# A change to a kernel

A Trainium2 kernel in Tile for eight cores. Each change is traced through the code before it is run; then its result is given, and at the end why.

## The inputs

From the reference program:

~~~python
kernel_name = 'mk_hybrid_d1_jaxref_r8_485be2'
~~~

The reference program's inputs, by name, type and shape, before any split over the cores:

~~~text
L0_attn_a_x: bfloat16 [16, 256, 128]
L0_attn_a_w_qkv: bfloat16 [128, 384]
L0_attn_a_w_out: bfloat16 [128, 128]
L0_attn_a_head_scales: bfloat16 [8]
L0_attn_b_Wq: bfloat16 [128, 128]
L0_attn_b_Wk: bfloat16 [128, 128]
L0_attn_b_Wv: bfloat16 [128, 128]
L0_ffn_Wr: bfloat16 [8, 128]
L0_ffn_br: bfloat16 [8]
L0_ffn_W1: bfloat16 [8, 512, 128]
L0_ffn_b1: bfloat16 [8, 512]
L0_ffn_W2: bfloat16 [8, 128, 512]
L0_ffn_b2: bfloat16 [8, 128]
L0_ffn_gamma: bfloat16 [128]
L0_ffn_beta: bfloat16 [128]
~~~

## The kernel

This version passes the check below.

~~~python
import concourse.bass as bass
from concourse import mybir
F32 = mybir.dt.float32
BF = mybir.dt.bfloat16
U32 = mybir.dt.uint32
ALU = mybir.AluOpType
ACT = mybir.ActivationFunctionType
AX = mybir.AxisListType
P = 128
LEAD = 12.0
PIN = False
def input_shard_spec():
    return {"L0_attn_a_x": (("core_a", "core_b", "hbm"), None, None)}
class Buf:
    def __init__(self, make=None, bank=False, ap=None):
        self.make, self.bank, self.ap = make, bank, ap
        self.slot = None
        self.writers, self.readers = [], []
        self.left = 0
    def __getitem__(self, k):
        return self.ap[k]
class Node:
    __slots__ = ("cost", "fn", "deps", "outs", "w", "r", "cp", "bias", "n", "end", "eng", "cols", "wait")
LAT = {"T": 0.17, "A": 0.22, "D": 0.13, "P": 0.18, "S": 1.0}
class Plan:
    def __init__(self, banks):
        self.nodes, self.banks, self.bias = [], banks, 0.0
        self.direct = None
    def op(self, cost, fn, r=(), w=(), acc=False):
        n = Node()
        n.cost, n.fn, n.w, n.r = cost, fn, w, r
        if self.direct is not None:
            self.direct(n)
            return
        n.deps, n.outs, n.bias, n.n = set(), [], self.bias, len(self.nodes)
        for t in r:
            n.deps.update(t.writers)
        for t in w:
            if acc and t.writers:
                n.deps.add(t.writers[0])
            else:
                n.deps.update(t.writers)
                n.deps.update(t.readers)
        for t in r:
            t.readers.append(n)
        for t in w:
            t.writers.append(n)
        for t in {id(t): t for t in (*r, *w)}.values():
            t.left += 1
        n.deps.discard(n)
        self.nodes.append(n)
    def order(self):
        for n in self.nodes:
            for d in n.deps:
                d.outs.append(n)
            n.wait = len(n.deps)
        for n in reversed(self.nodes):
            own = min(c / 1950.0 if e == "T" else c for e, c in n.cost.items())
            lat = max(LAT[e] for e in n.cost)
            n.cp = own + max([lat + o.cp for o in n.outs], default=0.0)
        free = {e: 0.0 for e in "TADPS"}
        ready = {e: [] for e in "TADPS"}
        avail = {}
        ticks = {}
        used = [None] * self.banks
        out = []
        def push(n):
            avail[n] = max([d.end + (LAT[d.eng] if d.eng != e0 else min(LAT[d.eng], 0.13 if d.eng != "T" else 0.0))
                            for d in n.deps for e0 in (next(iter(n.cost)),)], default=0.0)
            for e in n.cost:
                ready[e].append(n)
        for n in self.nodes:
            if n.wait == 0:
                push(n)
        now, left, running = 0.0, len(self.nodes), []
        while left:
            progress = False
            for e in "TADPS":
                if free[e] > now + 1e-9:
                    continue
                best = None
                for n in ready[e]:
                    if avail[n] > now + 1e-9:
                        continue
                    need = sum(1 for t in n.w if t.bank and t.slot is None)
                    if need > used.count(None):
                        continue
                    if best is None or n.cp + n.bias > best.cp + best.bias:
                        best = n
                if best is None:
                    continue
                n = best
                for x in n.cost:
                    ready[x].remove(n)
                for t in n.w:
                    if t.bank and t.slot is None:
                        t.slot = used.index(None)
                        used[t.slot] = t
                c = n.cost[e]
                if e == "T":
                    k = int(now / 3.41)
                    f = 1950.0 if ticks.get(k - 1, 0) >= 3060 else 1200.0
                    ticks[k] = ticks.get(k, 0) + c
                    c = c / f
                n.eng, n.end = e, now + c
                free[e] = n.end
                out.append((now, len(out), n))
                running.append(n)
                left -= 1
                progress = True
            if progress:
                continue
            nxt = min([free[e] for e in "TADPS" if free[e] > now + 1e-9] +
                      [avail[n] for e in "TADPS" for n in ready[e] if avail[n] > now + 1e-9] +
                      [n.end for n in running], default=None)
            now = max(now, nxt)
            for n in [n for n in running if n.end <= now + 1e-9]:
                running.remove(n)
                for o in n.outs:
                    o.wait -= 1
                    if o.wait == 0:
                        push(o)
                for t in {id(t): t for t in (*n.r, *n.w)}.values():
                    t.left -= 1
                    if t.left == 0 and t.bank and t.slot is not None:
                        used[t.slot] = None
        self.span = max(n.end for n in self.nodes)
        return out
def kernel(tc, ins, outs):
    nc = tc.nc
    out = outs[0]
    x_d = ins["L0_attn_a_x"]
    NB = 2
    nc.scalar.preload_act_table_set("natural_log_exp_and_others")
    with (
        tc.sbuf_pool(name="const", bufs=1) as cp,
        tc.sbuf_pool(name="work", bufs=1) as wp,
        tc.psum_pool(name="ps", bufs=1) as ps,
    ):
        plan = Plan(8)
        op = plan.op
        serial = [0]
        engines = {"T": nc.tensor, "A": nc.scalar, "D": nc.vector, "P": nc.gpsimd, "S": nc.sync}
        def sb(shape, dt, name):
            return Buf(ap=cp.tile(shape, dt, name=name))
        def rot(shape, dt, tag, bufs):
            return Buf(make=lambda: wp.tile(shape, dt, name=tag, tag=tag, bufs=bufs))
        def bank(shape, dt):
            t = Buf(bank=True)
            t.make = lambda: ps.tile(shape, dt, name="bank", tag=f"bank{t.slot}")
            return t
        def emit(n):
            for t in n.w:
                if t.ap is None:
                    t.ap = t.make()
            if PIN:
                seen = len(nc.cur_bb.bb.instructions)
            n.fn(n.eng)
            if PIN:
                pin(n.eng, seen)
        last = {}
        def pin(e, seen):
            for i in nc.cur_bb.bb.instructions[seen:]:
                if e != "S" and e in last and last[e].engine == i.engine:
                    tc.add_manual_dep(i, last[e].name,
                                      mybir.DependencyInfo(mybir.DependencyClass.NoSync, mybir.DependencyReason.DATA),
                                      reason="order")
                last[e] = i
        def pe(cols, fn, r, w, acc=False):
            op({"T": cols}, lambda e: fn(), r, w, acc)
        def dve(us, fn, r, w):
            op({"D": us}, lambda e: fn(nc.vector), r, w)
        def act(us, fn, r, w):
            op({"A": us}, lambda e: fn(nc.scalar), r, w)
        def pool(us, fn, r, w):
            op({"P": us}, lambda e: fn(nc.gpsimd), r, w)
        def dma(us, fn, r, w):
            op({"S": us}, lambda e: fn(nc.sync), r, w)
        def copy(dst, src, n, r, w, half=False):
            def go(e):
                if e == "A":
                    nc.scalar.copy(out=dst(), in_=src())
                else:
                    nc.vector.tensor_copy(out=dst(), in_=src())
            op({"A": n / 1200.0 + 0.052, "D": n / (1920.0 if half else 960.0) + 0.065}, go, r, w)
        x_bf = [sb([P, 2, P], BF, f"x_bf{b}") for b in range(NB)]
        for b in range(NB):
            nc.sync.dma_start(out=x_bf[b][:], in_=x_d[b].rearrange("(t p) d -> p t d", p=P))
        hs = sb([P, 8], BF, "hs")
        wqkv = sb([P, 384], BF, "wqkv")
        nc.scalar.dma_start(out=wqkv[:], in_=ins["L0_attn_a_w_qkv"][:, :])
        nc.scalar.dma_start(out=hs[:], in_=ins["L0_attn_a_head_scales"][:].partition_broadcast(P))
        ident = sb([P, P], BF, "ident")
        shift = sb([P, P], BF, "shift")
        nc.gpsimd.memset(ident[:], 0.0)
        nc.gpsimd.affine_select(out=ident[:], in_=ident[:], compare_op=ALU.not_equal, fill=1.0,
                                base=0, pattern=[[-1, P]], channel_multiplier=1)
        nc.gpsimd.affine_select(out=shift[:], in_=ident[:], compare_op=ALU.not_equal, fill=-1.0,
                                base=-127, pattern=[[0, P]], channel_multiplier=1)
        w1r = [sb([P, 4, 512], BF, f"w1r{h}") for h in range(2)]
        w1full = cp.tile([P, 8, 512], BF, name="w1T")
        w1T = [Buf(ap=w1full[:, e, :]) for e in range(8)]
        w2T = [sb([P, 4, 4, P], BF, f"w2T{h}") for h in range(2)]
        wr_n = sb([8, P], BF, "wr_n")
        br_n = sb([8, 1], BF, "br_n")
        b2_n = sb([8, P], BF, "b2_n")
        nc.gpsimd.dma_start(out=wr_n[:], in_=ins["L0_ffn_Wr"][:, :])
        nc.gpsimd.dma_start(out=br_n[:], in_=ins["L0_ffn_br"][:].unsqueeze(1))
        nc.gpsimd.dma_start(out=w1full[127:128, :, :], in_=ins["L0_ffn_b1"][:, :].unsqueeze(0))
        for h in range(2):
            e4 = slice(4 * h, 4 * h + 4)
            nc.sync.dma_start_transpose(out=w1r[h][:].rearrange("p e f -> p (e f)"),
                                        in_=ins["L0_ffn_W1"][e4].rearrange("e f d -> (e f) d"))
        wout = sb([P, P], BF, "wout")
        nc.scalar.dma_start(out=wout[:], in_=ins["L0_attn_a_w_out"][:, :])
        x_pr = sb([P, NB, 2, P], BF, "x_pr")
        nc.scalar.dma_start(out=x_pr[:], in_=x_d.rearrange("b (p t) d -> p b t d", t=2))
        wb_n = sb([P, 3, P], BF, "wb_n")
        for h in range(2):
            e4 = slice(4 * h, 4 * h + 4)
            nc.sync.dma_start_transpose(out=w2T[h][:].rearrange("p c e d -> p c (e d)"),
                                        in_=ins["L0_ffn_W2"][e4].rearrange("e d f -> (e d) f"))
        nc.gpsimd.dma_start(out=b2_n[:], in_=ins["L0_ffn_b2"][:, :])
        gam = sb([P, P], BF, "gam")
        bet = sb([P, P], BF, "bet")
        nc.sync.dma_start(out=bet[:], in_=ins["L0_ffn_beta"][:].partition_broadcast(P))
        for i, k in enumerate(("Wq", "Wk", "Wv")):
            nc.sync.dma_start(out=wb_n[:, i, :], in_=ins["L0_attn_b_" + k][:, :])
        nc.sync.dma_start(out=gam[:], in_=ins["L0_ffn_gamma"][:].partition_broadcast(P))
        for t, us in [(x_bf[0], 2.6), (x_bf[1], 0.7), (hs, 0.1), (wqkv, 0.4), (wr_n, 0.1), (br_n, 0.0), (wout, 0.2),
                      (x_pr, 0.4), (w1r[0], 1.8), (w1r[1], 1.8), (w2T[0], 1.8), (w2T[1], 1.8)] + \
                [(b2_n, 0.1), (bet, 0.2), (wb_n, 0.9), (gam, 0.3)]:
            op({"S": us}, lambda e: None, (), (t,))
        cmask = sb([P, P], BF, "cmask")
        eps = sb([P, 1], F32, "eps")
        dirs = sb([P, 8, 3], F32, "dirs")
        nc.vector.memset(eps[:], 1e-5)
        s3 = 1.0 / (3.0 ** 0.5)
        for j in range(3):
            dv = dirs[:].rearrange("p (a m z) j -> p a m z j", m=2, z=1 << (2 - j))
            for m in range(2):
                nc.vector.memset(dv[:, :, m, :, j], (2 * m - 1) * s3)
        nc.gpsimd.memset(cmask[:], 1.0)
        nc.gpsimd.affine_select(out=cmask[:], in_=cmask[:], compare_op=ALU.is_ge, fill=0.0,
                                base=0, pattern=[[1, P]], channel_multiplier=-1)
        va = [sb([P, 2, 8, 17], BF, f"va_{b}") for b in range(NB)]
        vb = [sb([P, 2, 16, 9], BF, f"vb_{b}") for b in range(NB)]
        ya = [[sb([P, 2, P], BF, f"ya_{b}_{l}") for l in range(2)] for b in range(NB)]
        wrep = [[sb([P, 2, 4, 32], BF, f"wrep_{b}_{l}") for l in range(2)] for b in range(NB)]
        wqa = sb([P, 2, 4, 2, 16], BF, "wqa")
        wqb = sb([P, 4, 4, 4, 8], BF, "wqb")
        nc.vector.memset(wqa[:], 0.0)
        for b in range(NB):
            nc.gpsimd.memset(va[b][:, :, :, 16:17], 1.0)
            nc.gpsimd.memset(ya[b][0][:, :, 127:128], 1.0)
        iota8 = sb([P, 2, 8], F32, "iota8")
        for e in range(8):
            nc.gpsimd.memset(iota8[:, :, e:e + 1], float(e))
        for b in range(NB):
            nc.gpsimd.memset(wrep[b][0][:], 0.0)
        nc.gpsimd.memset(wqb[:], 0.0)
        for b in range(NB):
            nc.gpsimd.memset(vb[b][:, :, :, 8:9], 1.0)
            nc.gpsimd.memset(ya[b][1][:, :, 127:128], 1.0)
            nc.gpsimd.memset(wrep[b][1][:], 0.0)
        op({"P": 3.0}, lambda e: None, (), (ident, cmask, shift))
        x1 = [sb([P, 2, P], F32, f"x1_{b}") for b in range(NB)]
        x2 = [sb([P, 2, P], F32, f"x2_{b}") for b in range(NB)]
        x3 = [sb([P, 2, P], F32, f"x3_{b}") for b in range(NB)]
        xo = [sb([P, 2, P], BF, f"xo_{b}") for b in range(NB)]
        ind = sb([P, 32], BF, "ind")
        wbT = sb([P, 3, P], BF, "wbT")
        wrT = sb([P, 2, 8], BF, "wrT")
        def prep_wqa():
            wq_v = wqkv[:, 0:128].rearrange("p (h d) -> p h d", d=16)
            pr = sb([P, 8, 3], F32, "pr")
            prs = sb([P, 8], F32, "prs")
            wq4 = wqkv[:, 0:128].rearrange("p (i v d) -> p i v d", v=2, d=16)
            pr4 = pr[:].rearrange("p (i v) d -> p i v d", v=2)
            dve(0.1, lambda v: v.tensor_tensor(out=pr[:], in0=wq_v[:, :, 0:3], in1=dirs[:], op=ALU.mult),
                (wqkv,), (pr,))
            dve(0.1, lambda v: v.tensor_reduce(out=prs[:], in_=pr[:], axis=AX.X, op=ALU.add), (pr,), (prs,))
            dve(0.1, lambda v: v.scalar_tensor_tensor(out=prs[:], in0=prs[:], scalar=4.0, in1=hs[:], op0=ALU.mult,
                                                      op1=ALU.mult), (prs, hs), (prs,))
            dve(0.1, lambda v: v.tensor_tensor(out=pr[:], in0=dirs[:], in1=prs[:].unsqueeze(2).to_broadcast([P, 8, 3]),
                                               op=ALU.mult), (prs,), (pr,))
            for v in range(2):
                pool(0.17, lambda g, v=v: g.tensor_copy(out=wqa[:, v, :, v, 3:16], in_=wq4[:, :, v, 3:16]),
                     (wqkv,), (wqa,))
            for v in range(2):
                dve(0.08, lambda d, v=v: d.tensor_tensor(out=wqa[:, v, :, v, 0:3], in0=wq4[:, :, v, 0:3],
                                                         in1=pr4[:, :, v, :], op=ALU.add), (wqkv, pr), (wqa,))
        def prep_router():
            wr_a = sb([8, P], F32, "wr_a")
            wr127 = sb([8, 1], F32, "wr127")
            wr_hl = sb([8, 2, P], BF, "wr_hl")
            pool(0.1, lambda v: v.tensor_copy(out=wr127[:], in_=wr_n[:, 127:128]), (wr_n,), (wr127,))
            pool(0.3, lambda v: v.tensor_scalar(out=wr_a[:], in0=wr_n[:], scalar1=wr127[:], scalar2=None,
                                                op0=ALU.subtract), (wr_n, wr127), (wr_a,))
            pool(0.1, lambda v: v.tensor_copy(out=wr_a[:, 127:128], in_=br_n[:]), (br_n,), (wr_a,))
            pool(0.2, lambda v: v.tensor_copy(out=wr_hl[:, 0, :], in_=wr_a[:]), (wr_a,), (wr_hl,))
            pool(0.3, lambda v: v.tensor_tensor(out=wr_hl[:, 1, :], in0=wr_a[:], in1=wr_hl[:, 0, :], op=ALU.subtract),
                 (wr_a, wr_hl), (wr_hl,))
            dve(0.2, lambda v: v.tensor_reduce(out=ind[:], in_=ident[:].rearrange("p (j e) -> p e j", j=4), axis=AX.X,
                                               op=ALU.max), (ident,), (ind,))
            pw = bank([P, 2, 8], BF)
            def go():
                for i in range(2):
                    nc.tensor.transpose(pw[:, i, :], wr_hl[:, i, :], ident[0:8, 0:8])
            pe(128, go, (wr_hl, ident), (pw,))
            dve(0.08, lambda v: v.tensor_copy(out=wrT[:], in_=pw[:]), (pw,), (wrT,))
        def prep_w1():
            for e in range(8):
                pb = bank([P, 512], F32)
                pe(512, lambda e=e, pb=pb: nc.tensor.matmul(pb[:], lhsT=shift[:], rhs=w1r[e // 4][:, e % 4, :],
                                                            start=True, stop=True), (w1r[e // 4], shift), (pb,))
                copy(lambda e=e: w1T[e][0:127, :], lambda pb=pb: pb[0:127, :], 512, (pb,), (w1T[e],))
        def prep_wb():
            pb = bank([P, 3, P], BF)
            def go():
                for i in range(3):
                    nc.tensor.transpose(pb[:, i, :], wb_n[:, i, :], ident[:])
            pe(384, go, (wb_n, ident), (pb,))
            copy(lambda: wbT[:], lambda: pb[:], 384, (pb,), (wbT,), half=True)
            pq = wbT[:, 0, :].rearrange("p (i v d) -> p i v d", v=4, d=8)
            for v in range(4):
                pool(0.15, lambda g, v=v: g.tensor_copy(out=wqb[:, v, :, v, :], in_=pq[:, :, v, :]), (wbT,), (wqb,))
        def ln_stats(b, src, name):
            st = sb([P, 2, 6], F32, f"st{name}")
            mv = sb([P, 2, 2], F32, f"mv{name}")
            rs = sb([P, 2], F32, f"rs{name}")
            def s(v):
                for t in range(2):
                    v.bn_stats(out=st[:, t, :], in_=src[:, t, :])
                for t in range(2):
                    v.bn_aggr(out=mv[:, t, :], in_=st[:, t, :])
            dve(0.6, s, (src,), (st, mv))
            act(0.19, lambda a: a.activation(out=rs[:], in_=mv[:, :, 1], func=ACT.Ln, bias=eps[:]), (mv,), (rs,))
            act(0.1, lambda a: a.activation(out=rs[:], in_=rs[:], func=ACT.Exp, scale=-0.5), (rs,), (rs,))
            return mv, rs
        def ln_apply(eng, us, dst, src, mv, rs, n=P):
            def go(v):
                for t in range(2):
                    v.tensor_scalar(out=dst[:, t, 0:n], in0=src[:, t, 0:n], scalar1=mv[:, t, 0:1],
                                    scalar2=rs[:, t:t + 1], op0=ALU.subtract, op1=ALU.mult)
            eng(us, go, (src, mv, rs), (dst,))
        def transposed(src, ap, name):
            pt = bank([P, 2, P], BF)
            def go():
                for t in range(2):
                    nc.tensor.transpose(pt[:, t, :], ap(t), ident[:])
            pe(256, go, (src, ident), (pt,))
            dst = sb([P, 2 * P], BF, name)
            copy(lambda: dst[:], lambda: pt[:].rearrange("p t q -> p (t q)"), 256, (pt,), (dst,), half=True)
            return dst
        def attn(b, name, src, wqT, wq, nv, wkvT, wk, wv, V, hd, scale, causal):
            nh = 4 * nv
            mv, rs = ln_stats(b, src, name)
            y = sb([P, 2, P], BF, f"y{name}")
            ln_apply(dve, 0.46, y, src, mv, rs)
            yT = transposed(y, lambda t: y[:, t, :], f"yT{name}")
            kT = sb([P, 256], BF, f"kT{name}")
            qT = [sb([P, 2, 256], BF, f"qT{name}{g}") for g in range(nv // 2)]
            pk = bank([P, 256], F32)
            pe(256, lambda: nc.tensor.matmul(pk[:], lhsT=wk(), rhs=yT[:], start=True, stop=True), (yT, wkvT), (pk,))
            copy(lambda: kT[:], lambda: pk[:], 256, (pk,), (kT,))
            for g in range(nv // 2):
                pq = bank([P, 2, 256], F32)
                def go(pq=pq, g=g):
                    for v in range(2):
                        nc.tensor.matmul(pq[:, v, :], lhsT=wq(2 * g + v), rhs=yT[:], start=True, stop=True)
                pe(512, go, (yT, wqT), (pq,))
                copy(lambda g=g: qT[g][:], lambda pq=pq: pq[:], 512, (pq,), (qT[g],))
                if g == 0:
                    pv = bank([P, 2, P], F32)
                    def gov():
                        for t in range(2):
                            nc.tensor.matmul(pv[:, t, :], lhsT=yT[:, t * P:(t + 1) * P], rhs=wv(), start=True, stop=True)
                    pe(256, gov, (yT, wkvT), (pv,))
                    copy(lambda: V[:, :, :, 0:hd], lambda: pv[:].rearrange("p t (h d) -> p t h d", d=hd), 256, (pv,), (V,))
            po = bank([P, 2, nh, hd + 1], F32)
            first = [True]
            for g in range(nv // 2):
                for r in range(2):
                    for c in range(2):
                        qs = P if (causal and c == 1) else 0
                        nq = 256 - qs
                        Ss = [bank([P, 2, nq], F32) for _ in range(2)]
                        def go(Ss=Ss, g=g, r=r, c=c, qs=qs):
                            for v in range(2):
                                for rr in range(2):
                                    i = 2 * r + rr
                                    nc.tensor.matmul(Ss[rr][:, v, :], lhsT=kT[32 * i:32 * i + 32, c * P:(c + 1) * P],
                                                     rhs=qT[g][32 * i:32 * i + 32, v, qs:256], start=True, stop=True)
                        pe(2 * nq + 150, go, (kT, qT[g]), Ss)
                        for rr in range(2):
                            pT = rot([P, 2, 256], BF, f"pT{b}", 8)
                            S = Ss[rr]
                            act(2 * nq / 1200.0 + 0.052,
                                lambda a, pT=pT, S=S, nq=nq: a.activation(out=pT[:, :, 0:nq], in_=S[:], func=ACT.Exp,
                                                                          scale=scale), (S,), (pT,))
                            if causal:
                                dve(0.2, lambda v, pT=pT: v.tensor_tensor(
                                    out=pT[:, :, 0:P], in0=pT[:, :, 0:P],
                                    in1=cmask[:].unsqueeze(1).to_broadcast([P, 2, P]), op=ALU.mult), (pT, cmask), (pT,))
                            def gop(pT=pT, rr=rr, g=g, r=r, c=c, qs=qs):
                                for v in range(2):
                                    h = nv * (2 * r + rr) + 2 * g + v
                                    for t in range(2):
                                        if causal and t < c:
                                            continue
                                        o0 = t * P - qs
                                        nc.tensor.matmul(po[:, t, h, :], lhsT=pT[:, v, o0:o0 + P], rhs=V[:, c, h, :],
                                                         start=first[0], stop=True, skip_group_check=True)
                                        first[0] = False
                            pe(260, gop, (pT, V), (po,), acc=True)
            rl = sb([P, 2, nh], F32, f"rl{name}")
            dve(0.16, lambda v: v.reciprocal(out=rl[:], in_=po[:, :, :, hd]), (po,), (rl,))
            return po, rl
        def attn_a(b):
            po, rl = attn(b, f"a{b}", x_bf[b], wqa, lambda v: wqa[:, v].rearrange("p i v d -> p (i v d)"), 2,
                          wqkv, lambda: wqkv[:, 128:256], lambda: wqkv[:, 256:384], va[b], 16, 0.25, True)
            on = sb([P, 2, 8, 16], BF, f"on{b}")
            dve(0.34, lambda v: v.tensor_tensor(out=on[:], in0=po[:, :, :, 0:16],
                                                in1=rl[:].unsqueeze(3).to_broadcast([P, 2, 8, 16]), op=ALU.mult),
                (po, rl), (on,))
            oT = transposed(on, lambda t: on[:, t].rearrange("p h d -> p (h d)"), f"oT{b}")
            pr_ = bank([P, 2, P], F32)
            oTv = oT[:].rearrange("c (q t) -> c t q", t=2)
            def go():
                for t in range(2):
                    nc.tensor.matmul(pr_[:, t, :], lhsT=oTv[:, t, :], rhs=wout[:], start=True, stop=True)
            pe(256, go, (oT, wout), (pr_,))
            dve(0.34, lambda v: v.tensor_tensor(out=x1[b][:], in0=pr_[:], in1=x_pr[:, b], op=ALU.add), (pr_, x_pr),
                (x1[b],))
        def attn_b(b):
            po, rl = attn(b, f"b{b}", x2[b], wqb, lambda v: wqb[:, v].rearrange("p i v d -> p (i v d)"), 4,
                          wbT, lambda: wbT[:, 1, :], lambda: wbT[:, 2, :], vb[b], 8, 1.0 / (8.0 ** 0.5), False)
            on = sb([P, 2, 16, 8], F32, f"onb{b}")
            dve(0.34, lambda v: v.tensor_tensor(out=on[:], in0=po[:, :, :, 0:8],
                                                in1=rl[:].unsqueeze(3).to_broadcast([P, 2, 16, 8]), op=ALU.mult),
                (po, rl), (on,))
            dve(0.3, lambda v: v.tensor_tensor(out=x3[b][:], in0=on[:].rearrange("p t h d -> p t (h d)"), in1=x2[b][:],
                                               op=ALU.add), (on, x2[b]), (x3[b],))
        def ffn(b, l, src, dst):
            nm = f"f{b}{l}"
            mv, rs = ln_stats(b, src, nm)
            yg = ya[b][l]
            ln_apply(dve, 0.46, yg, src, mv, rs, 127)
            yT = transposed(yg, lambda t: yg[:, t, :], f"yT{nm}")
            yf = sb([P, 2, P], F32, f"yf{nm}")
            ln_apply(pool, 1.53, yf, src, mv, rs)
            xb = sb([P, 2, P], F32, f"xb{nm}")
            def goxb(g):
                i = g.tensor_tensor(out=xb[:], in0=src[:], in1=bet[:].unsqueeze(1).to_broadcast([P, 2, P]), op=ALU.add)
                if b == 1 and l == 0:
                    tc.hold_ready_signals([list(range(8))], i.ins)
            pool(0.62, goxb, (src, bet), (xb,))
            pl = bank([P, 2, 8], F32)
            def gol():
                for t in range(2):
                    for i in range(2):
                        nc.tensor.matmul(pl[:, t, :], lhsT=yT[:, t * P:(t + 1) * P], rhs=wrT[:, i, :],
                                         start=(i == 0), stop=(i == 1))
            pe(256, gol, (yT, wrT), (pl,))
            lg = sb([P, 2, 8], F32, f"lg{nm}")
            mx = sb([P, 2, 8], F32, f"mx{nm}")
            ix = sb([P, 2, 8], U32, f"ix{nm}")
            dl = sb([P, 2], F32, f"dl{nm}")
            ex = sb([P, 2], F32, f"ex{nm}")
            ixf = sb([P, 2, 2], F32, f"ixf{nm}")
            w01 = sb([P, 2, 2, 8], F32, f"w01{nm}")
            pw = sb([P, 2, 2], F32, f"pw{nm}")
            dve(0.08, lambda v: v.tensor_copy(out=lg[:], in_=pl[:]), (pl,), (lg,))
            def gom(v):
                for t in range(2):
                    v.max(out=mx[:, t, :], in_=lg[:, t, :])
            dve(0.16, gom, (lg,), (mx,))
            dve(0.08, lambda v: v.tensor_tensor(out=dl[:], in0=mx[:, :, 1], in1=mx[:, :, 0], op=ALU.subtract), (mx,), (dl,))
            act(0.1, lambda a: a.activation(out=ex[:], in_=dl[:], func=ACT.Exp), (dl,), (ex,))
            def goi(v):
                for t in range(2):
                    v.max_index(out=ix[:, t, :], in_max=mx[:, t, :], in_values=lg[:, t, :])
            dve(0.16, goi, (mx, lg), (ix,))
            dve(0.08, lambda v: v.tensor_copy(out=ixf[:].rearrange("p i t -> p t i"), in_=ix[:, :, 0:2]), (ix,), (ixf,))
            dve(0.1, lambda v: v.tensor_tensor(out=w01[:], in0=iota8[:].unsqueeze(1).to_broadcast([P, 2, 2, 8]),
                                               in1=ixf[:].unsqueeze(3).to_broadcast([P, 2, 2, 8]), op=ALU.is_equal),
                (ixf,), (w01,))
            dl1 = sb([P, 2], F32, f"dl1{nm}")
            dve(0.08, lambda v: v.tensor_scalar(out=dl1[:], in0=ex[:], scalar1=1.0, scalar2=None, op0=ALU.add), (ex,), (dl1,))
            dve(0.08, lambda v: v.reciprocal(out=pw[:, 0, :], in_=dl1[:]), (dl1,), (pw,))
            dve(0.08, lambda v: v.tensor_tensor(out=pw[:, 1, :], in0=pw[:, 0, :], in1=ex[:], op=ALU.mult), (pw, ex), (pw,))
            dve(0.1, lambda v: v.tensor_tensor(out=w01[:], in0=w01[:], in1=pw[:].unsqueeze(3).to_broadcast([P, 2, 2, 8]),
                                               op=ALU.mult), (w01, pw), (w01,))
            w = wrep[b][l]
            dve(0.13, lambda v: v.tensor_tensor(out=w[:, :, :, 0:8], in0=w01[:, 0].unsqueeze(2).to_broadcast([P, 2, 4, 8]),
                                                in1=w01[:, 1].unsqueeze(2).to_broadcast([P, 2, 4, 8]), op=ALU.add),
                (w01,), (w,))
            wT = transposed(w, lambda t: w[:, t].rearrange("p j e -> p (j e)"), f"wT{nm}")
            yE = [sb([P, 2, 256], BF, f"yE{nm}{g}") for g in range(4)]
            for k in range(2):
                pws = [bank([P, 2, 256], F32) for _ in range(2)]
                def go(k=k, pws=pws):
                    for j in range(2):
                        for i in range(2):
                            g = 2 * k + i
                            nc.tensor.matmul(pws[i][:, j, :],
                                             lhsT=ind[32 * g:32 * g + 32, 2 * g + j:2 * g + j + 1].to_broadcast([32, P]),
                                             rhs=wT[32 * g:32 * g + 32, :], start=True, stop=True)
                pe(512 + 150, go, (wT, ind), pws)
                for i in range(2):
                    dve(0.6, lambda v, i=i, k=k, pws=pws: v.tensor_tensor(
                        out=yE[2 * k + i][:], in0=pws[i][:], in1=yT[:].unsqueeze(1).to_broadcast([P, 2, 256]), op=ALU.mult),
                        (pws[i], yT), (yE[2 * k + i],))
            po = bank([P, 2, P], F32)
            def gob():
                for t in range(2):
                    nc.tensor.matmul(po[:, t, :], lhsT=wT[0:8, t * P:(t + 1) * P], rhs=b2_n[:], start=(t == 0), stop=True,
                                     skip_group_check=True)
            pe(256 + 150, gob, (wT, b2_n), (po,))
            for e in range(8):
                for g in range(2):
                    ph = bank([P, 2, 256], F32)
                    def go1(ph=ph, e=e, g=g):
                        for c in range(2):
                            f0 = (2 * g + c) * P
                            nc.tensor.matmul(ph[:, c, :], lhsT=w1T[e][:, f0:f0 + P], rhs=yE[e // 2][:, e % 2, :],
                                             start=True, stop=True)
                    pe(512, go1, (yE[e // 2], w1T[e]), (ph,))
                    hT = rot([P, 2, 256], BF, f"hT{b}", 8)
                    def relu(en, hT=hT, ph=ph):
                        if en == "A":
                            nc.scalar.activation(out=hT[:], in_=ph[:], func=ACT.Relu)
                        else:
                            nc.vector.tensor_scalar(out=hT[:], in0=ph[:], scalar1=0.0, scalar2=None, op0=ALU.max)
                    op({"A": 0.48, "D": 0.6}, relu, (ph,), (hT,))
                    def go2(hT=hT, e=e, g=g):
                        for c in range(2):
                            for t in range(2):
                                nc.tensor.matmul(po[:, t, :], lhsT=hT[:, c, t * P:(t + 1) * P],
                                                 rhs=w2T[e // 4][:, 2 * g + c, e % 4, :],
                                                 start=False, stop=True, skip_group_check=True)
                    pe(512, go2, (hT, w2T[e // 4]), (po,), acc=True)
            z = sb([P, 2, P], F32, f"z{nm}")
            dve(0.34, lambda v: v.tensor_tensor(out=z[:], in0=po[:], in1=yf[:], op=ALU.add), (po, yf), (z,))
            mv2, rs2 = ln_stats(b, z, nm + "z")
            def gog(v):
                for t in range(2):
                    v.scalar_tensor_tensor(out=z[:, t, :], in0=z[:, t, :], scalar=mv2[:, t, 0:1], in1=gam[:],
                                           op0=ALU.subtract, op1=ALU.mult)
            dve(0.52, gog, (mv2, gam), (z,))
            def god(v):
                for t in range(2):
                    v.scalar_tensor_tensor(out=dst[:, t, :], in0=z[:, t, :], scalar=rs2[:, t:t + 1], in1=xb[:, t, :],
                                           op0=ALU.mult, op1=ALU.add)
            dve(0.52, god, (z, rs2, xb), (dst,))
        def gather(b):
            every = cp.tile([P, 8, 2 * P], BF, name=f"every{b}")
            with tc.collective(replica_groups=[list(range(8))], shared_outs=[every[:]], sems=1) as cc:
                (recv,) = cc.sems
                inc = cc.remote_dma_broadcast_einops(every[:], xo[b][:].rearrange("p t d -> p (t d)"),
                                                     remote_sem=recv, repeat="R p f -> S p R f")
                cc.wait_inc(recv, inc, acquire=[every[:]])
            nc.sync.dma_start(out=out.rearrange("(r b) (p t) d -> b p r (t d)", b=2, t=2)[b], in_=every[:])
        prep_wqa()
        prep_router()
        prep_w1()
        prep_wb()
        for b in range(NB):
            plan.bias = LEAD * (1 - b)
            attn_a(b)
            ffn(b, 0, x1[b], x2[b])
            attn_b(b)
            ffn(b, 1, x3[b], xo[b])
            op({"P": 3.0}, lambda e, b=b: gather(b), (xo[b],), ())
        for _, _, n in plan.order():
            emit(n)
        print("model span", plan.span)
~~~

## The check

Each version is built for the chip and then run in the instruction-level simulator with its race detector on. The run must end, and the outputs must be finite and agree with the reference within bounds. A version can fail by a data race, a semaphore race, a deadlock, NaN or inf, wrong values, a read of memory that it has not written, or a refusal by the build. The simulator fills memory that was never written with NaN and refuses most reads of bytes that still belong to an earlier tile. Tile gives a tile its slot at its first write; tiles of one tag take their slots in the order in which the code first writes them, while other ready work may be reordered; a deadlock over slots is found when the kernel is built.

## Change 1, to the kernel above

~~~diff
--- before.py
+++ after.py
@@ -8,7 +8,7 @@
 AX = mybir.AxisListType
 P = 128
 LEAD = 12.0
-PIN = False
+PIN = True
 def input_shard_spec():
     return {"L0_attn_a_x": (("core_a", "core_b", "hbm"), None, None)}
 class Buf:
~~~

### Trace

1. The diff has one hunk: `PIN = False` becomes `PIN = True`. No buffer, shape, engine or semaphore is named. `emit` now takes `seen = len(nc.cur_bb.bb.instructions)` and calls `pin(n.eng, seen)`. Each new instruction of engine T, A, D or P gets a NoSync edge to the previous one of that engine. Tags touched indirectly: `bank0`..`bank7`, `pT0/1`, `hT0/1`.

2. Is the new call well formed? `tc.add_manual_dep(i, last[e].name, mybir.DependencyInfo(NoSync, DATA), reason="order")` matches the documented form, with `i` following `last[e]`. `last[e].engine == i.engine` keeps each edge within one engine. Dummy ops such as `lambda e: None` add no instructions, so `pin` loops over nothing. `gather` runs under "P" and its sync DMA leaves an SP instruction as `last["P"]`; the guard then drops a mismatched edge. How the collective's own signals react to the edges is not printed. No refusal appears here.

3. Do the edges alone contradict data dependencies? `order()` pushes a node only when `o.wait == 0`, after every dependency ended, and `emit` follows that list. Edges therefore run backwards in trace order, consistent with RAW and WAR. The order closes itself for data.

4. PSUM slots: does the pinned order respect bank reuse? `used[t.slot] = None` is executed only at `t.left == 0`, once all accessors of the model have ended. The next tile of that bank is traced later than all of them. Banks alone give no cycle.

5. SBUF rotation: does `order()` count the 8 slots of `hT{b}`? The admission test is `need = sum(1 for t in n.w if t.bank and t.slot is None)`. A `rot` Buf has `bank=False`, so its 8 slots are not modelled. A ninth `relu` can be placed before the first `go2`. Whether it is depends on PE priority.

6. Priority of `go1` against `go2`, same `plan.bias`. `go2`: cp = 512/1950 + 0.17 + tail. `go1`: cp = 0.26 + 0.17 + relu 0.48 + 0.22 + cp(go2), about 1.1 higher (the exact lead is 0.26 + 0.17 + 0.48 + 0.22). So T takes any available `go1` with a free bank before any `go2`.

7. Run the last `ffn` (b=1, l=1), where batch 0 no longer competes. `attn_b` before it and the router chain use T lightly, so a previous window under 3060 columns is likely and f = 1200: `go1` costs 512/1200 = 0.427. Four `pws` banks plus `po` are held at first, leaving three, and each `yE` (0.6 on D) frees another. One `yE` feeds four `go1` (1.7), so inputs do not run short. ACT drains one ph per 0.48 while D makes the `yE` tiles; then A and D together drain one per 0.267. Inflow of one per 0.427 hardly builds a backlog, so a bank is nearly always free.
   First trips: `go1` #1, #2, #3 at 0.427 spacing, no `go2`. Middle: `go1` #9 is issued with `go2` #1 still waiting. Last: `go1` #16, then `go2` #1. If the clock turns warm, `go1` takes 0.263 against 0.267 drained, still no bank shortage.

8. Pinned consequences. Relu #9 writes the ninth `hT1` of this ffn. With 8 slots it needs the slot of `hT` #1, released only after `go2` #1 reads it. `go2` #1 is pinned behind `go1` #16. With two or three ph outstanding, `used.index(None)` gives the lowest free bank, so a late `go1` (about #12 to #16) takes a bank whose previous tile was read by relu #9 or later. That `go1` waits for the relu, the relu waits for `go2` #1, and `go2` #1 waits for the `go1`: a cycle.

9. Does anything open it? With PIN off, `go2` #1 is ready work once its relu is done and may be issued ahead of later `go1`s, which empties a slot. The new edge forbids exactly that. No line ties `go2` to the ninth relu.

10. `pT`: attention A writes 4 pairs, so 8 tiles and no reuse inside it; attention B writes 16. The score matmuls also outrank `gop`, and `order()` again ignores the slots. ACT is the slow engine there, so T has idle time for `gop`; this is a lesser risk.

11. Weighing: data, operands and PSUM banks stay sound; a NoSync edge removes no semaphore. The fault is a slot cycle between T, A/D and tag `hT{b}`, found when the schedule is built. It rests on the model timing in step 7, an estimate rather than an exact run, but the other three `ffn` calls offer the same chance. The forecast is a deadlock at build.

Verdict before the run: it deadlocks (chance of passing: 17 in 100).

### Result

The version deadlocked.

~~~text
concourse.bass_interp.DeadlockException: Deadlock detected!
Tile hT0_746 (needed by I-747, InstActivation from kernel.py::533) is waiting for a slot of tag 'hT0' (without tag= or offset=, a tile's tag is its name) of pool 'work' (bufs=8); all of that tag's slots are held by hT0_702, hT0_708, hT0_713, hT0_721, hT0_726, hT0_734, hT0_736, hT0_744.
Tile bank_759 (needed by I-760, InstMatmult from kernel.py::527) is waiting for a slot of tag 'bank0' of pool 'ps' (bufs=1); all of that tag's slots are held by bank_738.
If the tiles on a line above must be live at the same time, raise bufs= for their tag or give some of them another tag.
Core 0, ins I-755, InstActivation from kernel.py::533 deadlocked waiting for instruction I-747, InstActivation from kernel.py::533 to start in instruction I-755
Core 0, ins I-758, InstTensorScalarPtr from kernel.py::535 deadlocked waiting for instruction I-755, InstActivation from kernel.py::533 to start in instruction I-758
Core 0, ins I-761, InstMatmult from kernel.py::527 deadlocked waiting for instruction I-760, InstMatmult from kernel.py::527 to start in instruction I-761
Core 0, ins I-763, InstMatmult from kernel.py::527 deadlocked waiting for instruction I-761, InstMatmult from kernel.py::527 to start in instruction I-763
Core 0, ins I-766, InstActivation from kernel.py::533 deadlocked waiting for instruction I-755, InstActivation from kernel.py::533 to start in instruction I-766
Core 0, ins I-766, InstActivation from kernel.py::533 deadlocked waiting for instruction I-758, InstTensorScalarPtr from kernel.py::535 to start in instruction I-766
Core 0, ins I-771, InstTensorScalarPtr from kernel.py::535 deadlocked waiting for instruction I-761, InstMatmult from /op
~~~

## Trying a fix

Steps 5 and 8 found this fault. In the message hT0_746 is the ninth tile, with all eight slots held, and bank_759 waits for bank0, held by bank_738. It is batch 0, not 1. The repair tried here supplies slots that `order()` ignores, for `pT` too.

~~~diff
--- before.py
+++ after.py
@@ -395,5 +395,5 @@
                         pe(2 * nq + 150, go, (kT, qT[g]), Ss)
                         for rr in range(2):
-                            pT = rot([P, 2, 256], BF, f"pT{b}", 8)
+                            pT = rot([P, 2, 256], BF, f"pT{b}", 16)
                             S = Ss[rr]
                             act(2 * nq / 1200.0 + 0.052,
@@ -528,5 +528,5 @@
                                              start=True, stop=True)
                     pe(512, go1, (yE[e // 2], w1T[e]), (ph,))
-                    hT = rot([P, 2, 256], BF, f"hT{b}", 8)
+                    hT = rot([P, 2, 256], BF, f"hT{b}", 16)
                     def relu(en, hT=hT, ph=ph):
                         if en == "A":
~~~

One `ffn` writes 16 `hT` tiles, and one attention at most 16 `pT` tiles. Data dependencies place the readers of an earlier layer's tiles before the next layer, so reuse never waits for a later pinned matmul. Four tags grow by 8 KiB each, to about 170 KiB of roughly 208 KiB per partition. The remaining risk is a hidden clash between the pins and `gather` or its held ready signals; a pass is likely. Chance of passing: 86 in 100.

The patched version passed the check.

The run confirms that 16 slots let the build finish with `PIN = True`; it was not run on a chip. The patch cures the fault for the check and keeps every pinned edge. It gives up 32 KiB per partition over four tags; the total of about 170 KiB is an estimate. No run tested the `pT` line alone, so its need is not proven. `order()` still counts no SBUF slots.

## Why change 1 failed

A pinned order is safe only if it never puts the instruction that frees a slot behind one that waits for that slot, directly or through other waits. The rule comes from the message's slot waits together with the NoSync edges of `pin`. `PIN = False` protected these lines before: a ready `go2` could be issued ahead of a later `go1` and free an `hT` slot. With 16 slots, the 8 × 2 tiles of one ffn need no reuse among themselves.

On a chip. The build stops while the instructions are being ordered, so no program exists and nothing reaches a chip.

The trace in hindsight. The forecast was right. Steps 5, 6 and 8 decided it: uncounted `hT` slots, `go1` ranked above `go2` by about 1.13, and the cycle through a bank.

Step 7 is doubtful in "`attn_b` before it and the router chain use T lightly" as far as `attn_b` goes. A score pair with its two `gop` costs 662 + 520 = 1182 columns, 0.985 at 1200, against 0.957 for its two exps on A. At that clock T can be nearly full, and a full window of 3.41 holds about 4,090 columns, more than the 3060 that make the model's next window warm (1950). The same count makes step 10 false at 1200 in "ACT is the slow engine there, so T has idle time for `gop`"; at 1950 it holds, since T then needs 0.606 for the 1182 columns.

The place in step 7, `b=1, l=1`, was a guess: the tag in the message belongs to batch 0. Its "`go1` #16, then `go2` #1" is also unshown. The result settles that a tag of the ffn, not `pT`, stopped the build first. Whether the `pT` risk of step 10 is real was not run; the patched version has 16 slots there. Its pass also shows that the edges around `gather`, left open in step 2, are accepted by the check.

To carry over. When a change pins a model's instruction order, check that the model counts every rotating tag it fixes, SBUF slots as well as PSUM banks; a consumer ordered after more producers than there are slots closes a cycle when an instruction pinned ahead of it waits for a producer that has no slot.
